# A change to a kernel

A Trainium2 kernel in raw Bass for eight cores. Each change is traced through the code before it is run; then its result is given, and at the end why.

## The inputs

The reference program's inputs, by name, type and shape, before any split over the cores:

~~~text
L0_attn_hidden_states: float32 [4, 512, 512]
L0_attn_Wq: float32 [512, 512]
L0_attn_Wkv: float32 [512, 32]
L0_attn_Wo: float32 [512, 512]
L0_ffn_route_w: float32 [8, 512]
L0_ffn_A: float32 [8, 16, 512]
L0_ffn_Bw: float32 [8, 512, 16]
L1_attn_w_qkv: float32 [1536, 512]
L1_attn_b_qkv: float32 [1536]
L1_attn_w_out: float32 [512, 512]
L1_attn_b_out: float32 [512]
L1_ffn_W_base: float32 [512, 512]
L1_ffn_b_base: float32 [512]
L1_ffn_lora_A: float32 [16, 8, 512]
L1_ffn_lora_B: float32 [16, 512, 8]
L1_ffn_router_W: float32 [16, 512]
L1_ffn_router_b: float32 [16]
L1_ffn_domain_prior: float32 [16]
L1_ffn_active: int32 [4]
~~~

## The kernel

This version passes the check below. Parts that the changes do not touch are left out, as marked.

~~~python
from contextlib import ExitStack
import numpy as np
import concourse.bass as bass
from concourse import mybir
F32 = mybir.dt.float32
F32R = mybir.dt.float32r
BF16 = mybir.dt.bfloat16
I32 = mybir.dt.int32
ALU = mybir.AluOpType
ACT = mybir.ActivationFunctionType
AX = mybir.AxisListType
CORES = 8
P = 128
BATCH, SEQ, D = 4, 512, 512
SHARERS = CORES // BATCH
KC = D // P
QT = SEQ // P
OWN = P // SHARERS
OWN_SEQ = SEQ // SHARERS
OT = OWN_SEQ // P
HEADS, HD = 32, 16
# ... lines 22 to 26 left out
SCORE_SCALE = HD ** -0.5
RSQRT_MAGIC = 1597463007.0
SIGN_BIT = -2.0 ** 31
UH = 4
# ... lines 31 to 40 stand in the diff
GATED = E0 * R0 + E0
PICKED = Z1 + A1
GROUPS = [(0, 1), (2, 3)]
OWN_GROUPS = [(0,), (1,)]
OTHERS = {"s": "select", "p": "pick", "c": "cut", "k": "project", "n": "rest"}
# ... lines 46 to 52 left out
def merged(steps, groups, order):
    at = {g: iter(steps) for g in "AB"}
    for g in order:
        if g in at:
            yield next(at[g]), groups["AB".index(g)]
# ... lines 58 to 61 left out
class Attention:
    def __init__(self, tag, own_k, width, groups, half, pieces, done_with, first, views=None):
        self.first = first
        self.tag, self.own_k, self.width, self.half = tag, own_k, width, half
        self.queries = width * QT
        self.rows = self.queries // P
        self.groups = groups
        self.pieces = pieces
# ... lines 70 to 78 left out
        self.at = {item: i for i, item in enumerate(order)}
# ... lines 80 to 83 left out
ATT0 = Attention(
# ... lines 85 to 87 left out
ATT1 = Attention(
# ... lines 89 to 92 left out
def macaron(nc, w, out):
    ctx = ExitStack()
    def sb(name, shape, dt=F32, c=ctx):
        return c.enter_context(nc.sbuf_tensor(name, shape, dt))
    def ps(name, shape, dt=F32):
        return ctx.enter_context(nc.psum_tensor(name, shape, dt))
    def sem(name):
        return ctx.enter_context(nc.semaphore(name))
    def sems(tag, names):
        return {n: sem(tag + n) for n in names.split()}
    def split(name, shape, c=ctx):
        return sb(name + "_high", shape, F32R, c), sb(name + "_low", shape, F32R, c)
    def dram(name, shape, dt=F32):
        return nc.dram_tensor(name, shape, dt, kind="Internal").ap()
    with ctx:
        x = sb("x", [P, QT, D])
        act_high, act_low = split("act", [P, KC, SEQ])
# ... lines 110 to 120 left out
        b_qk1 = sb("b_qk1", [P, 2 * CHUNKS])
        b_o1 = sb("b_o1", [P, D])
        b_v1 = sb("b_v1", [P, CHUNKS])
        sums = sb("sums", [P, 2, SEQ // HD])
        neg_max = sb("neg_max", [P, QT, UH])
# ... lines 126 to 132 stand in the diff
        number8 = sb("number8", [P, E0])
        mx, pick = sb("mx", [P, QT]), sb("pick", [P, QT])
        hit, gate = sb("hit", [P, QT, E0]), sb("gate", [P, QT, E0])
        lg, ex, al = (sb(n, [P, QT, A1]) for n in ("lg", "ex", "al"))
        nm, sm, rs = (sb(n, [P, QT]) for n in ("nm", "sm", "rs"))
        wz = sb("wz", [P, QT, Z1])
        def shared(first, then):
            made = []
            sizes = [sum((2 if t == BF16 else 4) * int(np.prod(s[1:])) for _, s, t in each) for each in (first, then)]
            with ExitStack() as c:
                made.append([sb(n, s, t, c) for n, s, t in first])
            with ExitStack() as c:
                made.append([sb(n, s, t, c) for n, s, t in then])
            sb(first[0][0] + "_place", [P, max(sizes) // 4])
            return made
        def pair(name, shape):
            return [(name + "_high", shape, F32R), (name + "_low", shape, F32R)]
# ... lines 150 to 163 stand in the diff
        w_v1, w_k1 = kv1[0:2], kv1[2:4]
        half_w = [P, KC, D // 2]
        first, then = shared(
            pair("w_q0", full) + pair("w_kv0", [P, KC, KV_COLS])
            + [("Qs0", [USED, STACKS, UH, SEQ], BF16)] + pair("w_o0", full)
            + [("staged", half_w, F32)] + pair("cut", half_w),
            pair("w_base", full) + [("gap", [P, D + P], F32)]
            + [("Qs1", [USED, STACKS, UH, OWN_SEQ], BF16), ("Ks1", [USED, STACKS, UH, SEQ], BF16)] + pair("w_q1", full))
        w_q0, w_kv0, Qs0, w_o0, staged, cut = first[0:2], first[2:4], first[4], first[5:7], first[7], first[8:10]
        w_base, Qs1, Ks1, w_q1 = then[0:2], then[3], then[4], then[5:7]
# ... lines 174 to 180 left out
        (lora_a, lora_b), (o_raw,) = shared([("lora_a", [P, D], F32), ("lora_b", [P, D], F32)], [("o_raw", [P, 2, SEQ], F32)])
        (rout,), (wzT,) = shared([("rout", [E1, D], F32)], [("wzT", [Z1 + 1, QT, P], F32)])
        rb, prior, lprior = sb("rb", [E1, 1]), sb("prior", [E1, 1]), sb("lprior", [E1, 1])
        bias_bc, ones16 = sb("bias_bc", [E1, P]), sb("ones16", [E1, P])
        Y = [ps(f"Y{t}", [P, 512]) for t in range(QT)]
# ... lines 186 to 194 stand in the diff
        got_raw0 = [sem("got_" + n) for n in ("wkv0", "wq0", "wo0")]
        got_ar0, got_b0, got_key_rows, got_slope, got_pos, got_rows, got_raw1, got_bias = (
            sem(n) for n in ("got_ar0", "got_b0", "got_key_rows", "got_slope", "got_pos", "got_rows", "got_raw1", "got_bias"))
        iotas, made_masks, zeroed, key_cut, slope_cut, slope_wide, keys_in = (
            sem(n) for n in ("iotas", "made_masks", "zeroed", "key_cut", "slope_cut", "slope_wide", "keys_in"))
        high0, low0, masks, s_pick, prior_log, picked, pick_read, pick_low = (
            sem(n) for n in ("high0", "low0", "masks", "s_pick", "prior_log", "picked", "pick_read", "pick_low"))
        got_staged, split1, cut_stored = sem("got_staged"), sem("split1"), sem("cut_stored")
        cut_in = {n: sem(n + "_in") for n in cut_dram}
        keys1_in, ones_in, own_in, stored = (
            sem(n) for n in ("keys1_in", "ones_in", "own_in", "stored"))
        ln_names = "s_ln xhat xt_ready xt_high "
        F = {"a_": sems("ab_", ln_names + "up_done s_gate wh_done wt_ready wt_done y_ready x_done"),
             "c_": sems("cd_", ln_names + "xt_low z_ready s_gate s_mix lg_done ex_done wz_done wt_ready wt_done y_ready x_done"),
             "p_": sems("pq_", ln_names + "xt_low v_ready v_done")}
        F.update({"b_": F["a_"], "d_": F["c_"], "q_": F["p_"]})
        def nth(tag, t):
# ... lines 212 to 221 stand in the diff
        HEAD0 = [("Q", 0), ("K", 0)] + [("Q", c) for c in range(1, CHUNKS)]
        HEAD1 = [(kind, c) for c in range(CHUNKS) for kind in "KQ"]
        BANKS0 = [Z[0], Z[3], Z[1], Z[2], Y[3]]
        BANKS1 = [Z[0], Z[2], Z[1], Z[3], Y[3]]
        START = steps_of("a_", FFN0) + steps_of("p_", ("ln", "T"))
        MIDDLE = [("m_", "out")] + steps_of("b_", FFN0) + steps_of("c_", FFN1) + steps_of("q_", ("ln", "T", "V"))
        LAST = [("h_", "out")] + steps_of("d_", FFN1)
# ... lines 229 to 231 left out
        def tile_of(t):
            return slice(t * P, (t + 1) * P)
        def x_of(tag):
            return x_own if tag == "d_" else x
        def head_items(at):
# ... lines 237 to 247 stand in the diff
            if not at.own_k:
                return buf[:, 0:len(members), :]
            each = at.views[kt]
            if len(members) == each:
                return buf[:, 0, 0:each * wide].rearrange("p (j w) -> p j w", w=wide)
            return buf[:, :, 0:each * wide].rearrange("p i (j w) -> p i j w", w=wide)
        def probs_of(at, kt, members):
            if not at.own_k:
                return probs[kt % 2][:, (members[0] - kt) * UH * P:(members[-1] + 1 - kt) * UH * P].rearrange("p (b w) -> p b w", w=UH * P)
            wide = at.queries - kt * at.width
            view = probs[kt % 2][:, 0:UH * wide].rearrange("p (j w) -> p j w", w=wide)
            each = at.views[kt]
            return view if each == len(members) else view.rearrange("p (i j) w -> p i j w", j=each)
        def probs_for(at, kt, j):
            wide = at.queries - kt * at.width
            if at.own_k:
                return probs[kt % 2][:, j * wide:(j + 1) * wide]
            return probs[kt % 2][:, 0:UH * wide].rearrange("p (b j w) -> p b j w", j=UH, w=P)[:, :, j, :]
        def item_read(eng, at, item):
            s = AT[at.tag]
            if item[0] == "M":
                eng.wait_ge(s["rows_out"], item[1] + 1)
# ... lines 270 to 286 stand in the diff
            return Ks1[0:rows, n % STACKS, j, cols] if at.own_k else k_all[0:rows, cols]
        with nc.Block() as block:
            @block.tensor
            def _(pe):
                def products(dst, factors, start=True, stop=True):
                    for i, (a, b) in enumerate(factors):
                        last = pe.matmul(dst, a, b, start=start and i == 0, stop=stop and i == len(factors) - 1)
# ... lines 294 to 302 left out
                def keep_busy(count):
                    for _ in range(count):
                        pe.matmul(Z[3].rearrange("p (k q) -> p k q", q=P), identb[:],
                                  identb[:].unsqueeze(1).broadcast_to([P, 512 // P, P]), start=True, stop=True)
# ... lines 307 to 360 left out
                def output(at, t, chunks):
                    s, weights = AT[at.tag], w_o1 if at.own_k else w_o0
                    pe.wait_ge(s["norm_done"], chunks[-1] + 1 + (t if chunks[-1] == CHUNKS - 1 else 0))
                    if chunks[0] == 0:
                        if t == QT - 1:
                            pe.wait_ge(s["o_done"], UNITS)
                        if t == 0:
                            for item in at.items[-TURNS:]:
                                item_read(pe, at, item)
                            if at.own_k:
# ... lines 371 to 374 left out
                    last = products(Y[t][:], thrice(act_cols(tile_of(t)), lambda k: (weights[0][:, k, :], weights[1][:, k, :]), chunks),
                                    start=chunks[0] == 0, stop=chunks[-1] == CHUNKS - 1)
                    if chunks[-1] == CHUNKS - 1:
                        last.then_inc(s["out_done"], 1)
                run = {"T": turn_rows, "up": up, "down": down, "z": low_rank, "base": base, "experts": experts, "V": values_of_tile}
                def step(tag, name, tiles):
                    for t in tiles:
                        if name == "turn":
                            (turn_gated if tag in ("a_", "b_") else turn_mixed)(tag, t)
                        elif name == "out":
                            output(ATT0 if tag == "m_" else ATT1, t, range(CHUNKS - 1, CHUNKS))
                        elif name in run:
                            run[name](tag, t)
                def project(at, i, kind, c, tokens=slice(0, SEQ)):
                    s = AT[at.tag]
                    cols = slice(c * P, (c + 1) * P)
                    if not at.own_k:
                        weights = w_kv0 if kind == "K" else w_q0
                        cols = slice(0, KV_COLS) if kind == "K" else cols
                    else:
                        weights = w_k1 if kind == "K" else w_q1
                    if at.own_k and kind == "Q":
                        moving = lambda k: tuple(a[:, k, :].rearrange("p (t q) -> p t q", q=P)[:, :, 0:OWN] for a in (act_high, act_low))
                        tokens = slice(0, at.queries)
                    else:
                        moving = lambda k: (act_high[:, k, tokens], act_low[:, k, tokens])
                    if i >= len(BANKS0):
                        pe.wait_ge(s["rest_done"], i - len(BANKS0) + 1)
                    last = products(head_bank(at, i)[0:cols.stop - cols.start, tokens],
                                    thrice(lambda k: (weights[0][:, k, cols], weights[1][:, k, cols]), moving))
                    if tokens.stop == (at.queries if kind == "Q" else SEQ):
                        last.then_inc(s["proj"], 1)
                def max_scores(at, n, lo, hi):
                    s = AT[at.tag]
                    for g in range(lo, hi):
# ... lines 410 to 414 left out
                        qt, heads = at.groups[g]
                        wide, mask = at.keys(g), causal_own if at.own_k else causal
                        masked = SHARERS * P if at.own_k else P
                        view = turning[at.at[item] % 3][:, 0:len(heads) * wide].rearrange("p (h k) -> p h k", k=wide)
                        for i, j in enumerate(heads):
                            pe.matmul(view[:, i, :], queries(at, n)[0:MAX0, j, tile_of(qt)],
                                      keys(at, n, j, MAX0, slice(0, wide)), start=i == 0, stop=False)
                        pe.matmul(view[:, :, wide - masked:wide], identb[:],
                                  mask[:].unsqueeze(1).broadcast_to([P, len(heads), masked]),
                                  start=False, stop=True).then_inc(s["ready"], 1)
                def max_rows(at, n):
                    s, item = AT[at.tag], ("M", n)
                    pe.wait_ge(s["max_split"], n + 1)
                    item_read(pe, at, at.items[at.at[item] - 3])
                    rows = PARTS * UH * at.rows
                    pe.matmul(turning[at.at[item] % TURNS][0:rows, 0:P], nm_parts[:, 0:rows], identb[:], start=True, stop=True
                              ).then_inc(s["ready"], 1)
                def scores(at, n, i):
                    s, NP = AT[at.tag], len(at.pieces)
                    kt, members = at.pieces[i]
                    if i == 0:
                        pe.wait_ge(s["max_in"], (n + 1) * 16)
                    if n * NP + i >= 2:
                        pe.wait_ge(s["exp_done"], n * NP + i - 1)
                    if at.own_k:
                        each, wide = at.views[kt], at.queries - kt * at.width
# ... lines 441 to 456 left out
                    last.then_inc(s["s_ready"], 1)
                def values(at, n, kt):
                    s, NP = AT[at.tag], len(at.pieces)
                    pe.wait_ge(s["exp_done"], n * NP + at.done_with[kt])
                    if kt == 0 and n > 0:
                        pe.wait_ge(s["o_done"], n)
# ... lines 463 to 466 left out
                    last.then_inc(s["pv_done"], 1)
                def gather(at, n):
                    s, r = AT[at.tag], (n % 2) * UH * HD
                    pe.wait_ge(s["o_done"], n + 1)
# ... lines 471 to 474 left out
                def units(at):
                    G, NP, s = len(at.groups), len(at.pieces), AT[at.tag]
                    mid = (at.half + G + 1) // 2
# ... lines 478 to 480 left out
                    pe.wait_ge(AT[at.tag]["lo_done"], len(head_items(at)))
# ... lines 482 to 518 left out
                    pe.wait_ge(s["exp_done"], UNITS * NP)
# ... lines 520 to 534 left out
                def project_group(tiles):
# ... lines 536 to 539 left out
                    order = range(ATT0.first)
                    if tiles == GROUPS[0]:
                        order = sorted(order, key=lambda i: HEAD0[i][0] != "K")
                    for i in order:
                        kind, c = HEAD0[i]
                        pe.wait_ge(high0, 1 if kind == "K" else 2)
                        pe.wait_ge(low0, 1 if kind == "K" else 2)
                        project(ATT0, i, kind, c, slice(tiles[0] * P, (tiles[-1] + 1) * P))
# ... lines 548 to 555 left out
                s = AT["m_"]
                for i in range(ATT0.first, len(HEAD0)):
                    project(ATT0, i, *HEAD0[i])
                pe.wait_ge(s["rest_done"], HEAD0.index(("K", 0)) + 1)
                pe.wait_ge(s["v_in"], 1)
                for t in range(QT):
# ... lines 562 to 568 stand in the diff
                pe.wait_ge(s["v_read"], 1)
                units(ATT0)
                first_half = slice(0, len(GROUPS[0]) * P)
                for (tag, name), tiles in merged(MIDDLE, GROUPS, MIDDLE_ORDER):
                    step(tag, name, tiles)
                    if tag == "project":
# ... lines 575 to 577 left out
                        for i in EARLY_KEYS:
                            project(ATT1, i, *HEAD1[i], first_half)
                s = AT["h_"]
                pe.wait_ge(split1, SPLIT_AT["w_k1"])
                pe.wait_ge(cut_in["w_q1"], 32)
                for i, (kind, c) in enumerate(HEAD1):
                    if i == QT:
                        pe.wait_ge(F["q_"]["v_done"], QT)
# ... lines 586 to 591 stand in the diff
                for (tag, name), tiles in merged(LAST, OWN_GROUPS, LAST_ORDER):
                    step(tag, name, tiles)
            @block.scalar
            def _(act):
                def take_rows(tag, t):
                    s = F[tag]
                    act.wait_ge(s["xt_ready"], nth(tag, t))
                    act.copy((xT if tag in ("a_", "b_") else act_high)[:, :, tile_of(t)],
                             Y[t][:].rearrange("p (k q) -> p k q", k=KC)).then_inc(s["xt_high"], 1)
                def take_turned(tag, t):
                    s = F[tag]
                    act.wait_ge(s["wt_ready"], nth(tag, t))
                    if tag in ("a_", "b_"):
                        act.copy(whT[:, t, :], Y[t][:, 0:P]).then_inc(s["wt_done"], 1)
                    else:
                        act.copy(wzT[0:Z1, t, :], Z[t][0:Z1, 0:P]).then_inc(s["wt_done"], 1)
                def take_values(tag, t):
                    s = F[tag]
                    act.wait_ge(s["v_ready"], t + 1)
                    act.copy(vv1[:, t, :, :, 0], Y[t][:].rearrange("p (h d) -> p h d", h=HEADS)).then_inc(s["v_done"], 1)
                def exp_logits(tag, t):
                    s = F[tag]
                    act.wait_ge(s["lg_done"], nth(tag, t))
                    act.activation(ex[:, t, :], lg[:, t, :], ACT.Exp, bias=nm[:, t:t + 1],
                                   accum_out=sm[:, t:t + 1]).then_inc(s["ex_done"], 1)
                run = {"V": take_values, "T": take_rows, "turn": take_turned, "z": exp_logits}
                def step(tag, name, tiles):
                    for t in tiles:
# ... lines 620 to 644 stand in the diff
                        act.wait_ge(s["max_in"], n * 16)
                    act.wait_ge(s["ready"], at.at[("M", n)] + 1)
                    rows = PARTS * UH * at.rows
                    act.copy(nm_rows[0:rows, :], turning[at.at[("M", n)] % TURNS][0:rows, 0:P]).then_inc(s["rows_out"], 1)
                def exps(at, n, i):
                    s, NP = AT[at.tag], len(at.pieces)
                    kt, members = at.pieces[i]
                    if n * QT + kt >= 2:
                        act.wait_ge(s["pv_done"], n * QT + kt - 1)
                    act.wait_ge(s["s_ready"], n * NP + i + 1)
                    act.activation(probs_of(at, kt, members), scores_view(at, i), ACT.Exp, scale=SCORE_SCALE).then_inc(s["exp_done"], 1)
                def units(at):
                    s, NP = AT[at.tag], len(at.pieces)
                    copy_max(at, 0)
                    for n in range(UNITS):
                        for i in range(NP - 2):
                            exps(at, n, i)
                        if n + 1 < UNITS:
                            copy_max(at, n + 1)
                        exps(at, n, NP - 2)
                        exps(at, n, NP - 1)
                        if n >= 2:
                            act.wait_ge(s["packed"][n % 2], (n // 2) * 32)
                        act.wait_ge(s["pv_done"], (n + 1) * QT)
# ... lines 669 to 675 stand in the diff
                    if tag == "cut":
                        for i, (m, (h, _)) in enumerate(((kv0, w_kv0), (q0, w_q0))):
                            act.wait_ge(got_raw0[i], 16)
                            act.copy(h[:], m[:]).then_inc(high0, 1)
# ... lines 680 to 682 left out
                    if tag == "pick":
                        act.wait_ge(picked, 1)
                        act.copy(w_z1[0][:].rearrange("p k m -> p (k m)"), Z[0][:, 0:KC * PICKED]).then_inc(pick_read, 1)
                        act.wait_ge(picked, 2)
                        act.copy(w_b1[0:Z1, :], Z[1][0:Z1, :]).then_inc(pick_read, 1)
                        act.wait_ge(picked, 3)
                        act.copy(gate_b[:], Z[2][:, 0:A1]).then_inc(pick_read, 1)
                for i, (kind, c) in enumerate(HEAD0):
                    high(ATT0, i, kind, c)
                units(ATT0)
# ... lines 693 to 695 left out
                for i, (kind, c) in enumerate(HEAD1):
                    high(ATT1, i, kind, c)
                units(ATT1)
# ... lines 699 to 701 left out
            def _(dve):
                V_SCALE = (1024.0 / 27.0) ** 2
                LN = 9
                def norm(tag, tiles):
# ... lines 706 to 712 left out
                    def statistics(t, v, y, a):
                        if tag == "a_":
                            dve.wait_ge(got_x[t], 16)
                        elif tag in ("b_", "d_"):
                            dve.wait_ge(AT["m_" if tag == "b_" else "h_"]["x_done"], t + 1)
# ... lines 718 to 774 left out
                def mix(tag, tiles):
# ... lines 776 to 780 left out
                    for j, t in enumerate(tiles):
                        dve.wait_ge(s["s_mix"], base + j + 1)
                        dve.tensor_scalar(al[:, t, :], ex[:, t, :], rs[:, t:t + 1], 2.0, ALU.mult, ALU.mult).then_inc(s["s_mix"], 1)
                    for j, t in enumerate(tiles):
                        dve.wait_ge(s["s_mix"], base + G + j + 1)
                        dve.tensor_tensor(wz[:, t, :].rearrange("p (a r) -> p a r", a=A1),
                                          Z[t][:, 0:Z1].rearrange("p (a r) -> p a r", a=A1),
                                          al[:, t, :].unsqueeze(2).broadcast_to([P, A1, R1]), ALU.mult).then_inc(s["wz_done"], 1)
                def add_output(tag, tiles):
                    s = AT[tag]
                    for t in tiles:
                        xt = (x_own if tag == "h_" else x)[:, t, :]
                        dve.wait_ge(s["out_done"], t + 1)
                        if tag == "h_":
                            dve.wait_ge(s["s_bias"], t + 1)
                        dve.tensor_tensor(xt, Y[t][:], xt, ALU.add).then_inc(s["x_done"], 1)
                run = {"ln": norm, "T": low_rows, "up": route, "down": add_half, "z": logits, "base": mix,
# ... lines 798 to 814 stand in the diff
                    else:
                        dve.tensor_tensor(left, src, h, ALU.subtract).then_inc(s["rest_done"], 1)
                    dve.wait_ge(s["rest_done"], i + 1)
                    dve.wait_ge(s["mid_done"], i + 1)
                    dve.tensor_tensor(l, left, m, ALU.subtract).then_inc(s["lo_done"], 1)
                def maxima(at, n, lo, hi):
                    s = AT[at.tag]
                    for g in range(lo, hi):
                        item = ("A", n, g)
                        dve.wait_ge(s["ready"], at.at[item] + 1)
                        if g == 0 and n > 0:
                            dve.wait_ge(s["max_split"], n)
                        qt, heads = at.groups[g]
                        m, wide = len(heads), at.keys(g)
                        dve.tensor_reduce(neg_max[:, qt, heads[0]:heads[0] + m],
                                          turning[at.at[item] % 3][:, 0:m * wide].rearrange("p (h k) -> p h k", h=m),
                                          AX.X, ALU.max, negate=True).then_inc(s["bank_read"], 1)
                def split_max(at, n):
                    s = AT[at.tag]
                    parts = nm_parts[:, 0:PARTS * UH * at.rows].rearrange("p (i h t) -> p i t h", i=PARTS, h=UH)
                    found, left = neg_max[:, 0:at.rows, :], nm_rest[:, 0:at.rows, :]
                    item_read(dve, at, ("A", n, len(at.groups) - 1))
                    if n > 0:
                        dve.wait_ge(s["ready"], at.at[("M", n - 1)] + 1)
                    dve.tensor_copy(parts[:, 0], found).then_inc(s["s_split"], 1)
                    dve.wait_ge(s["s_split"], 3 * n + 1)
                    dve.tensor_tensor(left, found, parts[:, 0], ALU.subtract).then_inc(s["s_split"], 1)
                    dve.wait_ge(s["s_split"], 3 * n + 2)
                    dve.tensor_copy(parts[:, 1], left).then_inc(s["s_split"], 1)
                    dve.wait_ge(s["s_split"], 3 * n + 3)
                    dve.tensor_tensor(parts[:, 2], left, parts[:, 1], ALU.subtract).then_inc(s["max_split"], 1)
# ... lines 846 to 854 left out
                def normalise(at, c, src, cols, inverses, k):
                    s, o = AT[at.tag], oT[:, c % 2, cols]
                    h, l = act_high[:, c, cols], act_low[:, c, cols]
                    dve.tensor_tensor(o, src, den[:, inverses, cols], ALU.mult).then_inc(s["s_norm"], 1)
# ... lines 859 to 936 left out
                dve.tensor_copy(slope_parts[:, 0:1], slope_rest[:]).then_inc(slope_cut, 1)
                dve.wait_ge(slope_cut, 2)
                dve.tensor_tensor(slope_rest[:], slope_rest[:], slope_parts[:, 0:1], ALU.subtract).then_inc(slope_cut, 1)
                dve.wait_ge(slope_cut, 3)
                dve.tensor_copy(slope_parts[:, 1:2], slope_rest[:]).then_inc(slope_cut, 1)
                dve.wait_ge(slope_cut, 4)
                dve.tensor_tensor(slope_parts[:, 2:3], slope_rest[:], slope_parts[:, 1:2], ALU.subtract).then_inc(slope_cut, 1)
# ... lines 944 to 961 left out
                for i in range(ATT0.first):
                    if i == 2:
                        dve.wait_ge(s["v_ready"], 1)
                        dve.tensor_copy(vv0[:, :, :, 0], Z[3][:, 0:QT * HD].rearrange("p (t d) -> p t d", t=QT)).then_inc(s["v_read"], 1)
# ... lines 966 to 979 left out
            def _(pool):
# ... lines 981 to 985 left out
                def split_half(i):
# ... lines 987 to 994 left out
                    if name == "w_base":
                        pool.wait_ge(AT["m_"]["proj"], len(HEAD0))
# ... lines 997 to 1016 left out
                pool.memset(vv0[:, :, :, 1], 1.0).then_inc(ones_in, 1)
                pool.wait_ge(got_key_rows, 16)
                pool.tensor_copy(key_parts[:, 0, :], key_rows[0:1, :]).then_inc(key_cut, 1)
                pool.wait_ge(key_cut, 1)
                pool.tensor_tensor(key_parts[:, 1, :], key_rows[0:1, :], key_parts[:, 0, :], ALU.subtract).then_inc(key_cut, 1)
                pool.memset(key_parts[:, 2, :], 1.0).then_inc(key_cut, 1)
# ... lines 1023 to 1027 left out
                pool.tensor_tensor(w_o0[1][:], o0[:], w_o0[0][:].bitcast(F32), ALU.subtract).then_inc(low0, 1)
                pool.wait_ge(low0, 3)
                for i in range(len(HALVES)):
                    split_half(i)
# ... lines 1032 to 1053 stand in the diff
                    sp.dma_start(queries(at, n)[MAX0:USED, :, :], nm_rows[0:rows, :]).then_inc(s["max_in"], 16)
                def pack(at, n):
                    s, c, r = AT[at.tag], n // 2, (n % 2) * UH * HD
                    rows = slice(r, r + UH * HD)
# ... lines 1058 to 1060 left out
                    sp.wait_ge(s["o_done"], n + 1)
                    sp.dma_start(sums[rows, c % 2, 0:at.queries // HD], o_raw[1:P:2 * HD, n % 2, 0:at.queries]
                                 ).then_inc(s["packed"][n % 2], 16)
                    sp.dma_start(oT[rows, c % 2, 0:at.queries], o_raw[0:P:2, n % 2, 0:at.queries]).then_inc(s["packed"][n % 2], 16)
                def store_inverses(at, c):
                    s = AT[at.tag]
                    sp.wait_ge(s["inverted"], c + 1)
                    sp.dma_start(inv_dram[at.tag][c].rearrange("h (d q) -> (h d) q", d=HD), sums[:, c % 2, 0:at.queries // HD]
                                 ).then_inc(s["inv_out"], 16)
                def load_inverses(at, c):
# ... lines 1071 to 1074 left out
                    sp.dma_start(den[:, 0, 0:at.queries], inv_dram[at.tag][c].unsqueeze(1).broadcast_to([CH, HD, at.queries])
                                 ).then_inc(s["inv_in"], 16)
                def units(at):
                    load_max(at, 0)
                    for n in range(UNITS):
                        if n + 1 < UNITS:
                            load_max(at, n + 1)
                        if at.own_k and 1 <= n <= KC:
# ... lines 1083 to 1093 left out
                        if n // 2 < CHUNKS - 1:
                            pack(at, n)
                for k in range(2):
                    sp.dma_start(slope[:, k, :], w["slopes"][:, k, :, 0:HD]).then_inc(got_slope, 16)
                sp.dma_start(key_rows[:], w["key_rows"]).then_inc(got_key_rows, 16)
# ... lines 1099 to 1115 left out
                sp.dma_start(b_qk1[:], w["bqk1"]).then_inc(got_bias, 16)
                sp.dma_start(b_v1[:], w["bv1"]).then_inc(got_bias, 16)
                sp.dma_start(b_o1[:], w["bo1"].partition_broadcast(P)).then_inc(got_bias, 16)
                sp.wait_ge(key_cut, 3)
                for k in range(3):
# ... lines 1121 to 1165 stand in the diff
                    sp.dma_start(out[t], x_own[:, t, :]).then_inc(stored, 16)
                sp.wait_ge(stored, OT * 16)
HALVES = [("w_q1", 0), ("w_v1", 0), ("w_q1", 1), ("w_v1", 1), ("w_o1", 0), ("w_k1", 0), ("w_o1", 1), ("w_k1", 1),
          ("w_base", 0), ("w_base", 1)]
SPLIT_AT = {name: 2 * (HALVES.index((name, 1)) + 1) for name, _ in HALVES}
PICKS = 16
def kernel(**inputs):
# ... lines 1173 to 1175 left out
    def by_dim(m):
        return m.reshape(*m.shape[:-1], CHUNKS, CH, HD).swapaxes(-1, -2).reshape(m.shape)
# ... lines 1178 to 1180 left out
    slopes = (HD ** 0.5 * 2.0 ** (-0.25 * np.arange(1, HEADS + 1))).astype(np.float32)
    hi = (slopes.view(np.uint32) & np.uint32(0xFFFFF000)).view(np.float32)
    same = {
# ... lines 1184 to 1186 left out
        "wkv0": np.concatenate([kv[:, :HD]] * 3 + [np.zeros_like(kv[:, :HD]), kv[:, HD:]], axis=1),
# ... lines 1188 to 1192 left out
        "bqk1": np.concatenate([by_dim(b_qkv[:D]), by_dim(b_qkv[D:2 * D])]).reshape(2 * CHUNKS, P).T,
        "bv1": b_qkv[2 * D:].reshape(CHUNKS, P).T,
# ... lines 1195 to 1226 left out
    rows = np.stack([r.results[c]["out_x"] for c in range(CORES)]).reshape(BATCH, SHARERS, QT, OWN, D)
    return np.ascontiguousarray(rows.transpose(0, 2, 1, 3, 4).reshape(BATCH, SEQ, D))
~~~

## The check

Each version is built for the chip and then run in the instruction-level simulator with its race detector on. The run must end, and the outputs must be finite and agree with the reference within bounds. A version can fail by a data race, a semaphore race, a deadlock, NaN or inf, wrong values, a read of memory that it has not written, or a refusal by the build. The simulator fills memory that was never written with NaN and refuses most reads of bytes that still belong to an earlier tile.

## Change 1, to the kernel above

~~~diff
--- before.py
+++ after.py
@@ -31,10 +31,11 @@
 UNITS = HEADS // UH
 CH = P // HD
 CHUNKS = HEADS // CH
-STACKS = 6
+STACKS = 5
 PARTS = 3
-SLOPE0 = 6 * HD
-MAX0 = SLOPE0 + 6
+TERMS = 6
+SLOPE0 = TERMS * HD
+MAX0 = SLOPE0 + TERMS
 USED = MAX0 + PARTS
 V0 = 64
 KV_COLS = V0 + HD
@@ -126,7 +127,7 @@
         nm_parts = sb("nm_parts", [P, PARTS * UH * QT], BF16)
         nm_rest = sb("nm_rest", [P, QT, UH])
         nm_rows = sb("nm_rows", [PARTS * UH * QT, P], BF16)
-        key_rows, key_parts = sb("key_rows", [4, SEQ]), sb("key_parts", [1, 3, SEQ], BF16)
+        key_parts = sb("key_parts", [1, 3, SEQ], BF16)
         slope, slope_rest = sb("slope", [HEADS, 2, HD]), sb("slope_rest", [HEADS, 1])
         slope_parts = sb("slope_parts", [HEADS, PARTS], BF16)
         rest = sb("rest", [P, SEQ])
@@ -150,14 +151,15 @@
         full = [P, KC, D]
         (w_ar0, w_b0), (x_own,) = shared([("w_ar0", [P, KC, GATED], F32), ("w_b0", [P, D], F32)],
                                          [("x_own", [P, OT, D], F32)])
-        (q_parts0,), (q_parts1, k_parts1) = shared([("q_parts0", [P, 2 * PARTS, SEQ], BF16)],
-                                                   [("q_parts1", [P, 2 * PARTS, OWN_SEQ], BF16), ("k_parts1", [P, 2 * PARTS, SEQ], BF16)])
+        (q_parts0,), (q_parts1, k_parts1) = shared([("q_parts0", [P, 2 * TERMS, SEQ], BF16)],
+                                                   [("q_parts1", [P, 2 * TERMS, OWN_SEQ], BF16), ("k_parts1", [P, 2 * TERMS, SEQ], BF16)])
         (xhat,), (oT, den) = shared([("xhat", [P, QT, D], F32)], [("oT", [P, 2, SEQ], F32), ("den", [P, 2, SEQ], F32)])
         (xT, wh, whT), probs = shared([("xT", [P, KC, SEQ], F32), ("wh", [P, QT, E0 * R0], F32), ("whT", [P, QT, P], F32)],
                                       [("probs0", [P, UH * SEQ], F32), ("probs1", [P, UH * (SEQ - P)], F32)])
-        (k_all, v_first, vv0, k_parts0, slope_rows), (vv1,) = shared(
-            [("k_all", [USED, SEQ], BF16), ("v_first", [KV_COLS, SEQ], F32), ("vv0", [P, QT, HD, 2], F32),
-             ("k_parts0", [3 * HD, 2, SEQ], BF16), ("slope_rows", [HEADS, USED - SLOPE0, SEQ], BF16)],
+        k_all = sb("k_all", [USED, SEQ], BF16)
+        (key_rows, v_first, vv0, k_parts0, slope_rows), (vv1,) = shared(
+            [("key_rows", [4, SEQ], F32), ("v_first", [KV_COLS, SEQ], F32), ("vv0", [P, QT, HD, 2], F32),
+             ("k_parts0", [HD, TERMS, SEQ], BF16), ("slope_rows", [HEADS, TERMS, SEQ], BF16)],
             [("vv1", [P, QT, HEADS, HD, 2], F32)])
         (q0, kv0, o0), kv1 = shared([("w_q0", full, F32), ("w_kv0", [P, KC, KV_COLS], F32), ("w_o0", full, F32)],
                                     pair("w_v1", full) + pair("w_k1", full))
@@ -186,9 +188,7 @@
         pS = [ps(f"S{i}", [P, 2, 512]) for i in range(2)]
         Z = [pS[t // 2][:, t % 2, :] for t in range(QT)]
         turning, pO = Y[0:3], Y[3]
-        spread_q = {"m_": dram("spread_q0", (CHUNKS, USED, CH, SEQ), BF16),
-                    "h_": dram("spread_q1", (CHUNKS, USED, CH, OWN_SEQ), BF16)}
-        spread_k = dram("spread_k", (CHUNKS, USED, CH, SEQ), BF16)
+        slope_dram = dram("slope_terms", (TERMS, HEADS, SEQ), BF16)
         inv_dram = {"m_": dram("inv0", (CHUNKS, CH, SEQ)), "h_": dram("inv1", (CHUNKS, CH, OWN_SEQ))}
         cut_dram = {n: dram(n + "_cut", (2, P, KC, D)) for n in ("w_q1", "w_o1")}
         got_x = [sem(f"got_x{t}") for t in range(QT)]
@@ -212,10 +212,9 @@
             return t + 1 + (QT if tag in ("b_", "d_", "q_") else 0)
         AT = {}
         for at in (ATT0, ATT1):
-            s = sems(at.tag, "proj hi_done rest_done mid_done lo_done ready bank_read s_split max_split rows_out max_in s_ready exp_done pv_done o_done "
+            s = sems(at.tag, "proj hi_done rest_done mid_done lo_done again_done ready bank_read s_split max_split rows_out max_in s_ready exp_done pv_done o_done "
                              "gathered inverted inv_out inv_in norm_done s_norm out_done x_done " + ("s_bias" if at.own_k else "kv_in v_in v_ready v_read"))
-            s["spread_out"] = [sem(f"{at.tag}spread_out{i}") for i in range(2)]
-            s["keys_out"] = [sem(f"{at.tag}keys_out{i}") for i in range(2 if at.own_k else 0)]
+            s["keys_loaded"] = [sem(f"{at.tag}keys_loaded{i}") for i in range(STACKS if at.own_k else 0)]
             s["loaded"] = [sem(f"{at.tag}loaded{i}") for i in range(STACKS)]
             s["packed"] = [sem(f"{at.tag}packed{i}") for i in range(2)]
             AT[at.tag] = s
@@ -237,11 +236,21 @@
             return HEAD1 if at.own_k else HEAD0
         def head_bank(at, i):
             return (BANKS1 if at.own_k else BANKS0)[i % len(BANKS0)]
-        def part(at, kind, c, i):
-            return chunk_parts(at, kind, c)[:, i, :]
-        def chunk_parts(at, kind, c):
-            parts = q_parts0 if not at.own_k else q_parts1 if kind == "Q" else k_parts1
-            return parts[:, PARTS * (c % 2):PARTS * (c % 2 + 1), :]
+        Q_TERMS, K_TERMS = ((0, 3, 5), (1, 4), (2,)), ((0, 1, 2), (3, 4), (5,))
+        def term(at, kind, c, i):
+            buffer, wide = slice(TERMS * (c % 2), TERMS * (c % 2 + 1)), at.queries if kind == "Q" else SEQ
+            if not at.own_k:
+                slots = q_parts0[:, buffer] if kind == "Q" else k_parts0
+            else:
+                slots = (q_parts1 if kind == "Q" else k_parts1)[:, buffer]
+            return slots[:, i, 0:wide]
+        def terms(at, kind, c, slots):
+            buffer = TERMS * (c % 2)
+            if not at.own_k:
+                parts = q_parts0[:, buffer:buffer + TERMS] if kind == "Q" else k_parts0
+            else:
+                parts = (q_parts1 if kind == "Q" else k_parts1)[:, buffer:buffer + TERMS]
+            return parts[:, slots[0]:slots[-1] + 1:slots[1] - slots[0] if len(slots) > 1 else 1]
         def scores_view(at, i):
             kt, members = at.pieces[i]
             buf, wide = pS[i % 2], at.queries - kt * at.width
@@ -270,17 +279,20 @@
             else:
                 eng.wait_ge(s["bank_read"], at.max_at[item] + 1)
         def stack_loaded(eng, at, n):
-            loads = 2 if at.own_k else 1
-            eng.wait_ge(AT[at.tag]["loaded"][n % STACKS], (n // STACKS + 1) * loads * 16)
-        def store_parts(eng, at, i, kind, c):
+            eng.wait_ge(AT[at.tag]["loaded"][n % STACKS], (n // STACKS + 1) * (UH + 1) * 16)
+            if at.own_k:
+                eng.wait_ge(AT[at.tag]["keys_loaded"][n % STACKS], (n // STACKS + 1) * UH * 16)
+        def terms_done(eng, at, i):
             eng.wait_ge(AT[at.tag]["lo_done"], i + 1)
-            parts = chunk_parts(at, kind, c)
-            for row, first, count in ((0, 0, 3), (3, 1, 2), (5, 2, 1)):
-                if kind == "Q":
-                    src, spread, out_sem = parts[:, 0:count, :], spread_q[at.tag], AT[at.tag]["spread_out"][c % 2]
-                else:
-                    src, spread, out_sem = parts[:, first:first + 1, :].broadcast_to([P, count, SEQ]), spread_k, AT[at.tag]["keys_out"][c % 2]
-                eng.dma_start(spread[c, row * HD:(row + count) * HD].rearrange("(i d) h t -> (d h) i t", d=HD), src).then_inc(out_sem, 16)
+            eng.wait_ge(AT[at.tag]["again_done"], 2 * (i + 1))
+        def stack_free(eng, at, n):
+            if n >= STACKS:
+                eng.wait_ge(AT[at.tag]["s_ready"], (n - STACKS + 1) * len(at.pieces))
+        def load_heads(eng, at, n, kind, stack, out_sem):
+            for j in range(UH):
+                h, buffer = (n % 2) * UH + j, TERMS * (n // 2 % 2)
+                parts = q_parts0 if not at.own_k else q_parts1 if kind == "Q" else k_parts1
+                eng.dma_start(stack[0:SLOPE0, n % STACKS, j, :], parts[h::CH, buffer:buffer + TERMS, :]).then_inc(out_sem, 16)
         def queries(at, n):
             return (Qs1 if at.own_k else Qs0)[:, n % STACKS]
         def keys(at, n, j, rows, cols):
@@ -562,7 +574,7 @@
                     last = pe.transpose(Z[3][:, t * HD:(t + 1) * HD],
                                         v_first[V0:KV_COLS, tile_of(t)], ident[V0:KV_COLS, V0:KV_COLS])
                 last.then_inc(s["v_ready"], 1)
-                pe.wait_ge(s["kv_in"], 2 * 16)
+                pe.wait_ge(s["kv_in"], 16)
                 pe.wait_ge(keys_in, 3 * 16)
                 pe.wait_ge(masks, 4)
                 pe.wait_ge(ones_in, 1)
@@ -586,6 +598,7 @@
                     if i >= ATT1.first:
                         if i == ATT1.first:
                             pe.wait_ge(ones_in, 1 + QT)
+                            pe.wait_ge(keys1_in, 16)
                         max_scores(ATT1, 0, 0, TURNS)
                     project(ATT1, i, kind, c, slice(first_half.stop, SEQ) if i in EARLY_KEYS else slice(0, SEQ))
                 units(ATT1)
@@ -620,25 +633,29 @@
                         if name in run:
                             run[name](tag, t)
                 def high(at, i, kind, c):
-                    s = AT[at.tag]
+                    s, slots = AT[at.tag], Q_TERMS if kind == "Q" else K_TERMS
+                    rows, wide = slice(0, HD if kind == "K" and not at.own_k else P), at.queries if kind == "Q" else SEQ
                     act.wait_ge(s["proj"], i + 1)
+                    if c >= 2:
+                        for n in (2 * c - 4, 2 * c - 3):
+                            if kind == "Q":
+                                act.wait_ge(s["loaded"][n], (UH + 1) * 16)
+                            else:
+                                act.wait_ge(s["keys_loaded"][n], UH * 16)
+                    src = head_bank(at, i)[rows, 0:wide]
+                    if at.own_k:
+                        col = c + (CHUNKS if kind == "K" else 0)
+                        act.activation(term(at, kind, c, slots[0][0]), src, ACT.Identity, bias=b_qk1[:, col:col + 1]).then_inc(s["hi_done"], 1)
+                    else:
+                        act.copy(term(at, kind, c, slots[0][0]), src).then_inc(s["hi_done"], 1)
+                    act.wait_ge(s["hi_done"], i + 1)
+                    act.copy(terms(at, kind, c, slots[0][1:]), term(at, kind, c, slots[0][0]).unsqueeze(1).broadcast_to([rows.stop, 2, wide])
+                             ).then_inc(s["again_done"], 1)
                     if not at.own_k and kind == "K":
-                        act.copy(k_all[0:3 * HD, :], head_bank(at, i)[0:3 * HD, :]).then_inc(s["hi_done"], 1)
                         act.copy(v_first[V0:KV_COLS, :], head_bank(at, i)[V0:KV_COLS, :]).then_inc(s["v_in"], 1)
-                        mid, left = k_parts0[:, 0, :], rest[0:3 * HD, :]
-                    else:
-                        if c >= 2:
-                            act.wait_ge(s["spread_out" if kind == "Q" else "keys_out"][c % 2], PARTS * 16)
-                        wide = at.queries if kind == "Q" else SEQ
-                        src = head_bank(at, i)[:, 0:wide]
-                        if at.own_k:
-                            col = c + (CHUNKS if kind == "K" else 0)
-                            act.activation(part(at, kind, c, 0), src, ACT.Identity, bias=b_qk1[:, col:col + 1]).then_inc(s["hi_done"], 1)
-                        else:
-                            act.copy(part(at, kind, c, 0), src).then_inc(s["hi_done"], 1)
-                        mid, left = part(at, kind, c, 1), rest[:, 0:wide]
                     act.wait_ge(s["rest_done"], i + 1)
-                    act.copy(mid, left).then_inc(s["mid_done"], 1)
+                    act.copy(term(at, kind, c, slots[1][0]), rest[rows, 0:wide]).then_inc(s["mid_done"], 1)
+                    act.copy(term(at, kind, c, slots[1][1]), rest[rows, 0:wide]).then_inc(s["again_done"], 1)
                 def copy_max(at, n):
                     s = AT[at.tag]
                     if n > 0:
@@ -669,7 +686,7 @@
                         act.copy(o_raw[:, n % 2, 0:at.queries], pO[:, 0:at.queries]).then_inc(s["o_done"], 1)
                 act.wait_ge(slope_cut, 5)
                 act.copy(slope_rows[:].rearrange("h (k i) t -> h k i t", i=PARTS),
-                         slope_parts[:].unsqueeze(1).unsqueeze(3).broadcast_to([HEADS, (USED - SLOPE0) // PARTS, PARTS, SEQ])
+                         slope_parts[:].unsqueeze(1).unsqueeze(3).broadcast_to([HEADS, TERMS // PARTS, PARTS, SEQ])
                          ).then_inc(slope_wide, 1)
                 for (tag, name), tiles in merged(START, GROUPS, START_ORDER):
                     step(tag, name, tiles)
@@ -798,17 +815,14 @@
                        "experts": add_half, "out": add_output}
                 nothing = lambda tag, tiles: None
                 def low(at, i, kind, c):
-                    s = AT[at.tag]
+                    s, slots = AT[at.tag], Q_TERMS if kind == "Q" else K_TERMS
+                    rows, wide = slice(0, HD if kind == "K" and not at.own_k else P), at.queries if kind == "Q" else SEQ
+                    h, m, l = (term(at, kind, c, slots[k][0]) for k in range(PARTS))
+                    src, left = head_bank(at, i)[rows, 0:wide], rest[rows, 0:wide]
                     dve.wait_ge(s["hi_done"], i + 1)
-                    if not at.own_k and kind == "K":
-                        wide, rows = SEQ, slice(0, 3 * HD)
-                        h, m, l = k_all[rows, :], k_parts0[:, 0, :], k_parts0[:, 1, :]
-                    else:
-                        wide, rows = at.queries if kind == "Q" else SEQ, slice(0, P)
-                        h, m, l = (part(at, kind, c, k) for k in range(PARTS))
-                    src, left = head_bank(at, i)[rows, 0:wide], rest[rows, 0:wide]
                     if i:
                         dve.wait_ge(s["lo_done"], i)
+                        dve.wait_ge(s["again_done"], 2 * i)
                     if at.own_k:
                         col = c + (CHUNKS if kind == "K" else 0)
                         dve.scalar_tensor_tensor(left, src, b_qk1[:, col:col + 1], h, ALU.add, ALU.subtract).then_inc(s["rest_done"], 1)
@@ -1032,22 +1046,22 @@
                 pool.wait_ge(AT["m_"]["out_done"], QT)
                 for t in range(QT):
                     pool.memset(vv1[:, t, :, :, 1], 1.0).then_inc(ones_in, 1)
-                for i, (kind, c) in enumerate(HEAD1):
-                    if kind == "K":
-                        store_parts(pool, ATT1, i, kind, c)
+                for n in range(UNITS):
+                    terms_done(pool, ATT1, HEAD1.index(("K", n // 2)))
+                    if n == 0:
+                        pool.wait_ge(AT["m_"]["out_done"], QT)
+                    stack_free(pool, ATT1, n)
+                    load_heads(pool, ATT1, n, "K", Ks1, AT["h_"]["keys_loaded"][n % STACKS])
             @block.sync
             def _(sp):
                 def chunks(name):
                     return w[name].rearrange("(c p) m -> p c m", p=P)
                 def load_stack(at, n):
-                    s, c, heads = AT[at.tag], n // 2, slice((n % 2) * UH, (n % 2 + 1) * UH)
-                    if n >= STACKS:
-                        sp.wait_ge(s["s_ready"], (n - STACKS + 1) * len(at.pieces))
-                    sp.wait_ge(s["spread_out"][c % 2], PARTS * (c // 2 + 1) * 16)
-                    sp.dma_start(queries(at, n), spread_q[at.tag][c, :, heads, :]).then_inc(s["loaded"][n % STACKS], 16)
-                    if at.own_k:
-                        sp.wait_ge(s["keys_out"][c % 2], PARTS * (c // 2 + 1) * 16)
-                        sp.dma_start(Ks1[:, n % STACKS], spread_k[c, :, heads, :]).then_inc(s["loaded"][n % STACKS], 16)
+                    s, stack = AT[at.tag], Qs1 if at.own_k else Qs0
+                    stack_free(sp, at, n)
+                    terms_done(sp, at, head_items(at).index(("Q", n // 2)))
+                    load_heads(sp, at, n, "Q", stack, s["loaded"][n % STACKS])
+                    sp.dma_start(stack[SLOPE0:MAX0, n % STACKS], slope_dram[:, n * UH:(n + 1) * UH, 0:at.queries]).then_inc(s["loaded"][n % STACKS], 16)
                 def load_max(at, n):
                     s, rows = AT[at.tag], PARTS * UH * at.rows
                     sp.wait_ge(s["rows_out"], n + 1)
@@ -1121,45 +1135,27 @@
                     sp.dma_start(k_all[SLOPE0 + k * PARTS:SLOPE0 + (k + 1) * PARTS, :],
                                  key_parts[:, k:k + 1, :].broadcast_to([1, PARTS, SEQ])).then_inc(keys_in, 16)
                 sp.wait_ge(slope_wide, 1)
-                for c in range(CHUNKS):
-                    for tag in spread_q:
-                        sp.dma_start(spread_q[tag][c, SLOPE0:USED].rearrange("k h t -> h k t"),
-                                     slope_rows[c * CH:(c + 1) * CH, :, 0:spread_q[tag].shape[3]]).then_inc(got_rows, 16)
-                sp.wait_ge(keys_in, 3 * 16)
-                for c in range(CHUNKS):
-                    sp.dma_start(spread_k[c, SLOPE0:USED], k_all[SLOPE0:USED, :].unsqueeze(1).broadcast_to([USED - SLOPE0, CH, SEQ])
-                                 ).then_inc(keys1_in, 16)
+                sp.dma_start(slope_dram.rearrange("k h t -> h k t"), slope_rows[:]).then_inc(got_rows, 16)
                 s = AT["m_"]
-                sp.wait_ge(got_rows, 2 * CHUNKS * 16)
-                for i, (kind, c) in enumerate(HEAD0):
-                    if kind == "K":
-                        sp.wait_ge(s["mid_done"], i + 1)
-                        sp.dma_start(k_all[3 * HD:5 * HD, :], k_parts0[0:2 * HD, 0, :]).then_inc(s["kv_in"], 16)
-                        sp.wait_ge(s["lo_done"], i + 1)
-                        sp.dma_start(k_all[5 * HD:6 * HD, :], k_parts0[0:HD, 1, :]).then_inc(s["kv_in"], 16)
-                        load_stack(ATT0, 0)
-                        load_stack(ATT0, 1)
-                    else:
-                        store_parts(sp, ATT0, i, kind, c)
-                        if 0 < c and 2 * c < STACKS:
-                            load_stack(ATT0, 2 * c)
-                            load_stack(ATT0, 2 * c + 1)
+                sp.wait_ge(got_rows, 16)
+                load_stack(ATT0, 0)
+                terms_done(sp, ATT0, HEAD0.index(("K", 0)))
+                sp.dma_start(k_all[0:SLOPE0, :], k_parts0[:]).then_inc(s["kv_in"], 16)
+                for n in range(1, STACKS):
+                    load_stack(ATT0, n)
                 units(ATT0)
                 sp.wait_ge(s["out_done"], QT)
                 sp.wait_ge(cut_stored, len(cut_dram) * 2 * 32)
                 sp.wait_ge(split1, 2 * len(HALVES))
                 for p in range(2):
                     sp.dma_start(w_q1[p][:].bitcast(F32), cut_dram["w_q1"][p]).then_inc(cut_in["w_q1"], 16)
-                sp.wait_ge(keys1_in, CHUNKS * 16)
+                sp.dma_start(Ks1[SLOPE0:USED].rearrange("k n j t -> k (n j) t"),
+                             k_all[SLOPE0:USED, :].unsqueeze(1).broadcast_to([USED - SLOPE0, STACKS * UH, SEQ])).then_inc(keys1_in, 16)
                 for t in range(QT):
                     sp.wait_ge(F["c_"]["x_done"], t + 1)
                     sp.dma_start(x_own[(t % SHARERS) * OWN:(t % SHARERS + 1) * OWN, t // SHARERS, :], x[0:OWN, t, :]).then_inc(own_in, 16)
-                for i, (kind, c) in enumerate(HEAD1):
-                    if kind == "Q":
-                        store_parts(sp, ATT1, i, kind, c)
-                        for n in (2 * c, 2 * c + 1):
-                            if n < STACKS:
-                                load_stack(ATT1, n)
+                for n in range(STACKS):
+                    load_stack(ATT1, n)
                 units(ATT1)
                 for t in range(OT):
                     sp.wait_ge(F["d_"]["x_done"], nth("d_", t))
~~~

### Trace

1. Hunks in order.
 - Constants: `STACKS` 6 to 5, `TERMS = 6`; `SLOPE0` stays 96, `MAX0` 102, `USED` 105.
 - `key_rows` moves into the overlay under `vv1`, `k_all` moves out of it, `q_parts0/q_parts1/k_parts1` double, `k_parts0` becomes [16, 6, SEQ], `slope_rows` [32, 6, SEQ].
 - The DRAM spreads go; `slope_dram` comes.
 - Semaphores: `again_done` and `keys_loaded` are new, `spread_out` and `keys_out` go.
 - Helpers `term`, `terms`, `terms_done`, `stack_free`, `load_heads` replace `part` and `store_parts`.
 - PE: `kv_in` target 16, new wait on `keys1_in`.
 - ACT `high` writes duplicate slots; the slope broadcast narrows; DVE `low` waits on `again_done`.
 - Pool loads `Ks1`; SP loads stacks straight from SBUF.

2. Term pairing. `Q_TERMS` puts h at 0,3,5, m at 1,4, l at 2. `K_TERMS` puts h at 0,1,2, m at 3,4, l at 5. Slots 0 to 5 give hh, mh, lh, hm, mm, hl: the six products wanted. `terms(..., slots[0][1:])` gives 3:6:2 for Q and 1:3:1 for K, two slots each, matching `broadcast_to([rows.stop, 2, wide])`. The second m slot is written by the last `act.copy`, the l slot by DVE. All six slots are written.

3. Row order. `parts[h::CH, buffer:buffer + TERMS, :]` is [16, 6, T] into 96 rows, so row = 6d + i. Does the key side agree? `k_all[0:SLOPE0, :] <- k_parts0[:]` flattens [16, 6, 512] to 6d + i as well, and `Ks1` uses the same helper. `by_dim` puts dimension d, head h at partition 8d + h, so `h::8` picks one head, with h = (n%2)*4 + j. The passing `sums` load already depends on such flattening ([4, 512] into [64, 32]). Partitions step in dim 0 only on the source, as the Trainium skill's DMA page requires.

4. Slope and maximum rows. `slope_rows` has k = 2, i = 3, six rows. `slope_dram[:, 4n:4n+4, 0:queries]` is [6, 4, T] against `stack[96:102, n%5]`, the same shape. Key rows 96-98 are high, 99-101 low, 102-104 ones. Stack rows 102-104 no longer receive a filler: are they read before `load_max`? Maximum scores read `[0:MAX0]`, and `scores` waits for `max_in` at (n+1)*16. Closed.

5. Counts on `loaded`. Four heads plus one slope load give 80 per use; `stack_loaded` waits for 80 for n=0 to 4 and 160 for n=5 to 7. Keys add 64 per use. Every wait asks for the full total of its generation. Could n=5 increments help a wait for n=0? `stack_free` for n=5 waits for `s_ready` of 1*NP, after PE used stack 0. ACT's wait on `loaded[0]` at c=2 precedes the `again_done` that `terms_done` for Q2 needs, so n=5 cannot have started. The same holds for `keys_loaded`; stack 2 takes n=7, which needs chunk 3, after ACT's wait on 2 and 3.

6. Reuse of the term buffers. c=2 overwrites buffer 0 after stacks 0 and 1 are loaded; c=3 overwrites buffer 1 after 2 and 3. DVE's l write follows `hi_done`, hence those waits. Chunks 2 and 3 are the last users. ATT1's overlay of `q_parts0` is first written after ACT's `units(ATT0)`, which needs all eight stacks.

7. Deadlock, ATT0. HEAD0 is Q0, K0, Q1, Q2, Q3. SP loads 0 after Q0, then `k_all` after K0, then 1, then 2 and 3 after Q1, and 4 after Q2. ACT at Q2 needs 0 and 1; at Q3 it needs 2 and 3. No cycle. ATT1: K2 needs key stacks 0 and 1, K3 needs 2 and 3, which Pool issues after K0 and K1 alone; Q is alike on SP. Pool at n=5 waits for scores of unit 0, which need stacks 0 and 1 and all eight heads, and through ACT's waits stacks 2 and 3, but no stack from n=5 on. The later SP `load_stack` calls are in omitted lines of `units`; the printed lines show no order that breaks.

8. `rest` and `again_done`. ACT increments twice per item in FIFO order. DVE's `2 * i` wait in `low(i)` covers the second copy of item i-1, the last reader of `rest`; `mid_done` was waited for before. `terms_done` asks 2(i+1) and `lo_done` i+1, covering all six slots. The first extra copy reads h after `act.wait_ge(s["hi_done"], i + 1)`. Closed.

9. PSUM. For K0, ACT reads rows 64:80 of Z[3] while DVE may read rows 0:16 of that bank. These are quadrants 2 and 0, and the Trainium skill's PSUM page lets different quadrants run together. PE's transposes into Z[3] wait for `rest_done` 2 and `v_in` 1.

10. `vv1` overlay: first side 2048+2048+512+6144+6144 = 16896 bytes, then side 16384. `vv1` overwrites `key_rows`, `k_parts0` and `slope_rows`. Their last readers are ordered by `key_cut` through `keys_in`, `kv_in` 16, and `got_rows` before the loads PE waits for. `k_all` must live until the `Ks1` broadcast, and it is now separate. SP no longer waits for `keys_in`, but it waits for `out_done`, and PE waited for `keys_in` first.

11. Weight overlay. First: w_q0 to 16384, w_kv0 to 18944, Qs0 to 39424, w_o0 to 55808, staged to 59904, cut to 68096. Then: w_base to 16384, gap to 18944, Qs1 to 29184, Ks1 to 49664, w_q1 to 66048. Does Ks1 meet something new? It covers part of Qs0 and part of w_o0, both finished at `out_done` QT, which Pool and SP await. w_q1 covers part of w_o0, staged and part of cut; SP waits for `cut_stored` and `split1` as well. Ks1 rows 96:105 (SP) and 0:96 (Pool) are disjoint, and PE waits for `keys1_in` 16 before its first maxima.

12. Space. Parts region 9216 to 18432 (+9216), weight region 72192 to 68096 (-4096), `vv1` region 16384 to 16896 (+512), `k_all` +1024, `key_rows` -2048: net +4608 bytes per partition. The total cannot be formed because allocations are omitted. Semaphores: -6 +2 +5 -2 = -1.

13. Weighing. No printed line gives a fault. The riskiest new access is the direct read of the term slots by the stack loads against ACT's rewrite at c=2; `act.wait_ge(s["loaded"][n], (UH + 1) * 16)` and its key twin close it. The leftover risks are the 4608 bytes of growth and the unseen calls of `load_stack`. The forecast is that the version passes.

Verdict before the run: it passes the check (chance of passing: 82 in 100).

### Result

The version passed the check. It also gave the right result on a Trainium2 chip.

## Why change 1 passed

A near version failed with a data race:

~~~text
PsumBankConflict: PSUM bank conflict (core 0): DVE READ(S0) and the earlier Activation READ(S0) both use PSUM bank 4, partitions 0-31, and nothing orders them: the earlier instruction is Activation instruction #21 and engine DVE is only synchronized with Activation instructions through #20.
Prior Instruction I-2208 : ACT TensorCopy out=[dt.bfloat16@q_parts0_set+1536:[[6144, 128], [1024, 2], [1, 512]]] in=[dt.float32@S0_set:[[1024, 128], [0, 2], [1, 512]]]  update:S[m_again_done]++1
[cut]
~~~

From that version to this one:

~~~diff
--- before.py
+++ after.py
@@ -413,5 +413,4 @@
                     if i >= len(BANKS0):
                         pe.wait_ge(s["rest_done"], i - len(BANKS0) + 1)
-                        pe.wait_ge(s["again_done"], 2 * (i - len(BANKS0)) + 1)
                     last = products(head_bank(at, i)[0:cols.stop - cols.start, tokens],
                                     thrice(lambda k: (weights[0][:, k, cols], weights[1][:, k, cols]), moving))
@@ -647,9 +646,10 @@
                     if at.own_k:
                         col = c + (CHUNKS if kind == "K" else 0)
-                        copy = lambda dst, m: act.activation(dst, m, ACT.Identity, bias=b_qk1[:, col:col + 1])
+                        act.activation(term(at, kind, c, slots[0][0]), src, ACT.Identity, bias=b_qk1[:, col:col + 1]).then_inc(s["hi_done"], 1)
                     else:
-                        copy = lambda dst, m: act.copy(dst, m)
-                    copy(term(at, kind, c, slots[0][0]), src).then_inc(s["hi_done"], 1)
-                    copy(terms(at, kind, c, slots[0][1:]), src.unsqueeze(1).broadcast_to([rows.stop, 2, wide])).then_inc(s["again_done"], 1)
+                        act.copy(term(at, kind, c, slots[0][0]), src).then_inc(s["hi_done"], 1)
+                    act.wait_ge(s["hi_done"], i + 1)
+                    act.copy(terms(at, kind, c, slots[0][1:]), term(at, kind, c, slots[0][0]).unsqueeze(1).broadcast_to([rows.stop, 2, wide])
+                             ).then_inc(s["again_done"], 1)
                     if not at.own_k and kind == "K":
                         act.copy(v_first[V0:KV_COLS, :], head_bank(at, i)[V0:KV_COLS, :]).then_inc(s["v_in"], 1)
~~~

The change makes ACT write the high term three times while DVE reads the same projected bank for the remainder. The easiest break is there: `dve.wait_ge(s["hi_done"], i + 1)` orders DVE only after ACT's first copy.

The passing `high` keeps the duplicate off the bank. It reads `term(at, kind, c, slots[0][0]).unsqueeze(1)` in SBUF, after `act.wait_ge(s["hi_done"], i + 1)` orders that same-engine read after the write.

In the near version the duplicate read `src.unsqueeze(1)`, which is PSUM. The message's prior instruction fits: it reads `S0_set` with pattern `[0, 2]`, writes `q_parts0_set+1536` with step 1024 (slot 3, then slot 5), and increments `m_again_done`. It is ACT instruction #21. DVE was ordered through #20, most likely the copy that raised `hi_done`. Both engines could then read bank 4, partitions 0-31.

The deciding rule is in the Trainium skill's PSUM page, and the message applies it: two engines may not access one bank and quadrant at once, two reads included. ACT's remaining bank read beside DVE is `v_first`, on partitions 64-79 against 0-15, which are different quadrants.

The near version's run on a chip is not shown. By the skill page it risks a collision error and wrong reads.

The trace in hindsight. The forecast was right. The recounts agree: 16896, 68096 and 66048 bytes, +4608 net, 80 and 64 per stack, one semaphore fewer. Step 8 came nearest: it notes that the extra copy reads h after `hi_done`, but tests only the order of the data. Step 9 tests the bank only for K0's `v_first` read and never asks why the duplicate copy does not meet DVE in the bank, so the near version's fault is closed by a fact stated, not by an argument. Step 7 rested on left-out lines for the later `load_stack` calls, and step 12 could not form the space total. The build and the pass settle both doubts for this version.

To carry over. When a change adds a second read of a PSUM operand on one engine, check whether another engine's wait covers only the first read of that bank and quadrant. Reading the SBUF copy instead, after a wait on its writer, keeps the added instruction out of the bank.
